# A change to a kernel

A Trainium2 kernel in raw Bass. Each change is traced through the code before it is run; then its result is given, and at the end why.

## The inputs

From the reference program:

~~~python
kernel_name = 'mk_prb_d2_jaxref_r8_3b51f5'
~~~

The reference program's inputs, by name, type and shape:

~~~text
L0_attn_x: float32 [1, 2048, 128]
L0_attn_gamma: float32 [128]
L0_attn_w_q: float32 [128, 1024]
L0_attn_w_kv: float32 [128, 2048]
L0_attn_null_kv: float32 [16, 4, 64]
L0_attn_q_scale: float32 [64]
L0_attn_k_scale: float32 [64]
L0_attn_w_out: float32 [1024, 128]
L0_ffn_ln_g: float32 [128]
L0_ffn_ln_b: float32 [128]
L0_ffn_Wr: float32 [128, 7]
L0_ffn_W1: float32 [7, 128, 512]
L0_ffn_W3: float32 [7, 128, 512]
L0_ffn_W2: float32 [7, 512, 128]
L0_ffn_W1s: float32 [128, 512]
L0_ffn_W3s: float32 [128, 512]
L0_ffn_W2s: float32 [512, 128]
L1_attn_W_q: float32 [128, 128]
L1_attn_b_q: float32 [128]
L1_attn_W_k: float32 [128, 128]
L1_attn_b_k: float32 [128]
L1_attn_W_v: float32 [128, 128]
L1_attn_b_v: float32 [128]
L1_attn_W_o: float32 [128, 128]
L1_attn_b_o: float32 [128]
L1_ffn_Wg: float32 [128, 8]
L1_ffn_W1: float32 [8, 128, 512]
L1_ffn_b1: float32 [8, 512]
L1_ffn_W2: float32 [8, 512, 128]
L1_ffn_b2: float32 [8, 128]
~~~

## The kernel

This version passes the check below. Parts that the changes do not touch are left out, as marked.

~~~python
from contextlib import ExitStack
from dataclasses import dataclass
import numpy as np
import concourse.bass as bass
from concourse import mybir
ALU = mybir.AluOpType
ACT = mybir.ActivationFunctionType
F32 = mybir.dt.float32
F16 = mybir.dt.float16
BF16 = mybir.dt.bfloat16
U32 = mybir.dt.uint32
I32 = mybir.dt.int32
AX_X = mybir.AxisListType.X
P = 128
# ... lines 15 to 17 left out
QW = 512
NQB = T // QW
TPQ = QW // P
# ... lines 21 to 30 left out
SLOTS = (ROUTED[0] * CAP0, ROUTED[1] * CAP1)
ZERO_W = 2048
# ... lines 33 to 36 left out
NULLS = 2
# ... lines 38 to 49 left out
def chain(eng, sem):
    count = [0]
    def link(ins):
        count[0] += 1
        ins.then_inc(sem, 1)
        eng.wait_ge(sem, count[0])
# ... lines 56 to 58 left out
def spread(items, first, last, slots):
    out = [[] for _ in range(slots)]
    n = last - first + 1
    for k, it in enumerate(items):
        out[first + k * n // len(items)].append(it)
    return out
def spread_weighed(items, costs, first, last, room):
# ... lines 66 to 68 left out
    for item, cost in zip(items, costs):
# ... lines 70 to 73 left out
        out[slot].append(item)
# ... lines 75 to 77 left out
def layer_norm(link, dve, src, dst, cen, sq, col, last, var_ready, rstd_ready, turn):
# ... lines 79 to 81 left out
    link(dve.tensor_tensor(cen, src, col[:, 1, :].unsqueeze(2).to_broadcast(wide), ALU.subtract))
# ... lines 83 to 86 left out
    last(dve.tensor_tensor(dst, cen, col[:, 4, :].unsqueeze(2).to_broadcast(wide), ALU.mult))
def pick_top(link, dve, logits, best, eq, cand, first, mask, expert_less):
    wide = [P, NT, E]
    link(dve.reduce_max(best, logits, AX_X))
    link(dve.tensor_tensor(eq, logits, best.unsqueeze(2).to_broadcast(wide), ALU.is_equal))
# ... lines 92 to 95 left out
    link(dve.tensor_tensor(mask, expert_less, first.unsqueeze(2).to_broadcast(wide), ALU.is_equal))
def prepare(nc, mem, layer, dram):
    routed = E - 1 if layer == 0 else E
    capacity = CAP0 if layer == 0 else CAP1
    with ExitStack() as ctx:
        def sb(name, shape, dt=F32):
            return ctx.enter_context(nc.sbuf_tensor(f"{name}_{layer}", shape, dt))
        def sem(name):
            return ctx.enter_context(nc.semaphore(f"{name}_{layer}"))
# ... lines 105 to 120 left out
        before = sb("before", [P, 2 * NT, E])
# ... lines 122 to 168 left out
        def _(sp):
# ... lines 170 to 178 left out
            else:
                sp.dma_start(b2[:, :], dram["b2_1"]).then_inc(consts_loaded, 16)
                sp.dma_start(b_o[:, :], dram["b_o"].to_broadcast([P, D])).then_inc(consts_loaded, 16)
# ... lines 182 to 184 left out
            if layer == 0:
# ... lines 186 to 191 left out
                for n in range(2):
                    rows = mem.expert_in[n][0:SLOTS[n], :].rearrange("r d -> (r d)").rearrange("(p a) -> p a", p=P)
                    for at in range(0, SLOTS[n], ZERO_W):
                        end = min(at + ZERO_W, SLOTS[n])
                        sp.dma_start(rows[:, at:end], zeros[:, 0:end - at]).then_inc(zeros_stored, 16)
                        fills += 1
                sp.wait_ge(zeros_stored, 16 * fills)
            else:
                sp.dma_start(mem.w_qkv1[:, :], dram["w_qkv1"]).then_inc(ahead_loaded, 16)
                sp.dma_start(mem.b_qkv1[:, :], dram["b_qkv1"].to_broadcast([P, 3 * P])).then_inc(ahead_loaded, 16)
# ... lines 202 to 205 left out
        def _(dve):
# ... lines 207 to 265 left out
            if layer == 1:
                link(dve.tensor_tensor(soft[:, :, :], logits[:, :, :], best1.unsqueeze(2).to_broadcast([P, NT, E]),
# ... lines 268 to 270 left out
            ediff, den, inv = small[:, 7, :], small[:, 8, :], small[:, 9, :]
            if layer == 0:
                link(dve.tensor_scalar(den, ediff, 1.0, None, ALU.add))
                link(dve.reciprocal(pair[:, 0, :], den))
                link(dve.tensor_tensor(pair[:, 1, :], ediff, pair[:, 0, :], ALU.mult))
            else:
                link(dve.reduce_sum(den, soft[:, :, :], AX_X))
                link(dve.reciprocal(pair[:, 0, :], den))
# ... lines 279 to 281 left out
                link(dve.reciprocal(inv, inv))
                link(dve.tensor_tensor(pair[:, :, :], pair[:, :, :], inv.unsqueeze(1).to_broadcast([P, 2, NT]), ALU.mult))
# ... lines 284 to 297 left out
            for k, first in enumerate((first1, first2)):
# ... lines 299 to 308 left out
            if layer == 1:
                link(dve.tensor_tensor(pos_t, mask_t, mem.weights[layer][:, :].unsqueeze(2).to_broadcast([P, 2 * NT, E]), ALU.mult))
# ... lines 311 to 314 left out
                link(dve.tensor_tensor(mem.acc[:, :, :], mem.acc[:, :, :],
                                       b_o[:, :].unsqueeze(1).to_broadcast([P, NT, D]), ALU.add))
# ... lines 317 to 333 left out
        def _(act):
            if layer == 0:
                act.wait_ge(consts_loaded, loads)
            for n in range(NQB):
                cols = slice(QW * n, QW * n + QW)
                act.wait_ge(tiles_turned, TPQ * n + TPQ)
                if layer == 0:
                    act.activation(mem.yaT[:, NULLS + QW * n:NULLS + QW * n + QW], turned[n][:, :], ACT.Copy, scale=vecs[:, 0:1]).then_inc(act_read, 1)
# ... lines 342 to 345 left out
            else:
                act.activation(soft[:, 0, :], small[:, 6, 0:E], ACT.Copy).then_inc(exp_ready, 1)
# ... lines 348 to 393 left out
def experts(nc, mem, layer, dram, beside=None):
    with ExitStack() as ctx:
        def sb(name, shape, dt=F32):
            return ctx.enter_context(nc.sbuf_tensor(f"f_{name}_{layer}", shape, dt))
        def sem(name):
            return ctx.enter_context(nc.semaphore(f"f_{name}_{layer}"))
        def banks(name, n):
            return [ctx.enter_context(nc.psum_tensor(f"f_{name}{k}_{layer}", [P, QW], F32)) for k in range(n)]
# ... lines 402 to 448 left out
        def is_final(i):
            return isinstance(i, int) and i == final
        def is_block(g):
            return not isinstance(g, int) or g < all_blocks
# ... lines 453 to 514 left out
        def _(pe):
            def turn_rows(i, n):
                k = n % 2
                pe.wait_ge(rows_loaded[k], i * (per * row_dmas) + (n // 2 + 1) * row_dmas)
                for c, (at, count) in enumerate(tiles):
                    mm = pe.transpose(ps_x[k][:, at:at + count], rows[k][0:count, c, :], mem.ident[0:count, 0:count])
# ... lines 521 to 529 left out
            def down(k, b, where, ready, free, after_tile=None):
                pe.wait_ge(hidden_ready, ready)
                pe.wait_ge(y_read, free)
                for at, count in where:
                    for f in range(FC):
                        mm = pe.matmul(ps_y[b][0:count, at:at + D], hidden[:, b, f, at:at + count],
# ... lines 536 to 598 left out
        def _(dve):
# ... lines 600 to 610 left out
            def take(b, done, before):
                dve.wait_ge(down_done, done)
                dve.wait_ge(stored[b], before)
                for here, there in ([(result[b][:, 0:whole, :], ps_y[b][:, 0:P * whole])] +
                                    ([(result[b][0:odd, whole:whole + 1, :], ps_y[b][0:odd, P * whole:P * whole + D])] if odd else [])):
                    ins = dve.tensor_copy(here.rearrange("p c d -> p (c d)"), there)
                ins.then_inc(y_read, 1)
# ... lines 618 to 621 left out
            def step(i, blocks):
                places = iter(range(2 * FC * blocks))
                def along(count):
                    for _ in range(count if beside and is_final(i) else 0):
                        beside.vector(dve, next(places), 2 * FC * blocks)
                for n in range(blocks):
                    g = i * step_blocks + n
                    for f in range(FC):
# ... lines 630 to 634 left out
                        if f == FC - 1 and n > 0:
                            take((n - 1) % 2, g + shared, i * (per * row_dmas) + ((n - 1) // 2 + 1) * row_dmas)
                along(TPQ)
                take((blocks - 1) % 2, g + (shared + 1), i * (per * row_dmas) + ((blocks - 1) // 2 + 1) * row_dmas)
# ... lines 639 to 653 left out
NS0 = len(SLOTS0)
KT0 = NT + 1
ENDS0 = [SLOTS0.index((qb, TPQ * qb + TPQ - 1)) for qb in range(NQB)]
# ... lines 657 to 660 left out
WINDOW = 32
WPC = QW // WINDOW
# ... lines 663 to 670 left out
EARLY_AT0 = {0: (17, 20), 1: (21, 28), 2: (29, NS0 - 1)}
MAX_AT0 = [[("late", c) for c in part] for part in spread(LATE0, 0, len(LATE0) - 1, NS0)]
for qb0, (begin, end) in EARLY_AT0.items():
    for slot0, part0 in enumerate(spread(EARLY0[qb0], begin, end, NS0)):
# ... lines 675 to 678 left out
SUM_AT0 = {2 * g + 3: g for g in range(NQB)}
NEWTON_AT0 = 9
NORM_AT0 = {10 + g: g for g in range(NQB)}
TRANS_AT0 = {12 + g: g for g in range(NQB)}
# ... lines 683 to 690 stand in the diff
    what: tuple
    at: int
    num: int
    acts: bool
    nth: int
    free: tuple
class Ring0:
    def __init__(self, last=None):
        self.at, self.counts = 0, [0, 0]
        self.last = list(last or [None] * RING0)
    def put(self, kind, what, acts=False):
        bank = self.at % RING0
        unit = Unit(kind, what, self.at, sum(self.counts), acts, self.counts[acts], self.last[bank])
        self.last[bank] = (acts, unit.nth)
        self.at += 1
        self.counts[acts] += 1
        return unit
    def skip(self):
        self.at += 1
    def carried(self):
        assert self.at % RING0 == 0
        return [(acts, nth - self.counts[acts]) for acts, nth in self.last]
def prologue0():
    ring = Ring0()
    out = [ring.put("qk", (0, u), True) for u in range(QK_UNITS0)]
    out += [ring.put("v", (0, u), True) for u in range(V_UNITS0)]
    out += [ring.put("trans", (0, k, g)) for g in range(NQB) for k in range(2)]
    out += [ring.put("nulls", (0, a)) for a in range(2)]
    for qb in range(NQB - 1):
        for n, c in enumerate(EARLY0[qb]):
            out += [ring.put("max", (0, a, c)) for a in range(2)]
            if n == 2 and qb > 0:
                out.append(ring.put("turn", (0, qb - 1)))
# ... lines 724 to 733 stand in the diff
        one, two = [], []
        if not tail:
            if more and s == NULLS_AT0:
                one += [ring.put("nulls", (x + 1, a)) for a in range(2)]
            for which, c in MAX_AT0[s]:
                if which == "late" or more:
                    one += [ring.put("max", ((x + (which == "early")), a, c)) for a in range(2)]
        if s in TURN_AT0 and not tail:
# ... lines 742 to 759 stand in the diff
        out.append((n, x, s, one, two))
    while ring.at % RING0:
        ring.skip()
    return out, ring
# ... lines 764 to 767 left out
def base0(i):
    pro, one, mid = [(sum(b.counts), *b.counts) for b in BASE0]
    if isinstance(i, int) and i == 0:
        return pro
    return tuple(i * m + (p + f - m) for p, f, m in zip(pro, one, mid))
def place0(kind, what, first, last):
    for _, _, _, one, two in slots0(first, last)[0]:
        for unit in one + two:
# ... lines 776 to 779 left out
def attention0(nc, mem, dram):
    with ExitStack() as ctx:
        def sb(name, shape, dt=F32):
            return ctx.enter_context(nc.sbuf_tensor(f"a0_{name}", shape, dt))
        def sem(name):
            return ctx.enter_context(nc.semaphore(f"a0_{name}"))
# ... lines 786 to 796 left out
        q_shift = [sb(f"q_shift{x}", [P, T], F16) for x in range(2)]
        k_shift = sb("k_shift", [P, P], F16)
        values = [sb(f"values{x}", [P, KT0, 2, DH0]) for x in range(2)]
        table = [sb(f"table{x}", [P, 2, TAB_W]) for x in range(2)]
# ... lines 801 to 807 stand in the diff
        neg_max = sb("neg_max", [P, 2 * TPQ], F16)
        max_row = [sb(f"max_row{k}", [2 * TPQ, P], F16) for k in range(2)]
        back = [mem.y, mem.hT[:, :].rearrange("p (t d) -> p t d", d=D)]
        ps_st = [ctx.enter_context(nc.psum_tensor(f"a0_st{k}", [P, 2, QW], F32)) for k in range(2)]
        ps_ot = ctx.enter_context(nc.psum_tensor("a0_ot", [P, QW], F32))
        ring = [ctx.enter_context(nc.psum_tensor(f"a0_ring{k}", [P, QW], F32)) for k in range(RING0)]
# ... lines 814 to 821 left out
        done_v = sem("done_v")
        done_a = sem("done_a")
        st_full = sem("st_full")
        exp_done = sem("exp_done")
# ... lines 826 to 831 stand in the diff
        sq_done = sem("sq_done")
        ss_done = sem("ss_done")
        newton_step = sem("newton_step")
        qn_done = sem("qn_done")
        hi_done = sem("hi_done")
# ... lines 837 to 842 stand in the diff
        def _(sp):
            def load_pair(x, pair):
                for a in range(2):
                    sp.dma_start(table[x][:, a, :], flat(dram["head_table"][bass.ds(2 * pair + a, 1), :, :])).then_inc(pair_loaded[x], 16)
# ... lines 847 to 850 left out
            def load_nulls(x, pair):
                sp.dma_start(values[x][0:NULLS, 0, :, :].rearrange("n a d -> n (a d)"),
                             flat(dram["null_v"][bass.ds(pair, 1), :, :])).then_inc(null_loaded[x], 16)
            def turn_row(x, qb):
# ... lines 855 to 860 stand in the diff
                    more = x == 0 or (x == 1 and not last)
                    if s == 0 and more:
# ... lines 863 to 879 stand in the diff
            sp.wait_ge(zeroed, ZEROED0)
            load_pair(0, 0)
            load_out(0, 0)
            for unit in prologue0()[0]:
                if unit.kind == "turn":
                    sp.wait_ge(done_v, unit.nth + 1)
                    turn_row(*unit.what)
                if unit.kind == "v" and unit.what[1] == 0:
                    sp.wait_ge(done_a, unit.nth + 1)
# ... lines 889 to 897 left out
        def _(pe):
            def free(unit, base):
                if unit.free is not None:
                    acts, nth = unit.free
                    pe.wait_ge(done_a if acts else done_v, base[1 + acts] + nth + 1)
            def put(unit, base, pair, i):
                kind, what, bank = unit.kind, unit.what, bank_of(unit)
                free(unit, base)
                if kind == "nulls":
# ... lines 907 to 912 left out
                    for t in range(NT):
                        mm = pe.matmul(bank[:, NULLS * t:NULLS * t + NULLS], q_hi[x % 2][rows, P * t:P * t + P],
                                       k_hi[x % 2][rows, 0:NULLS], start=True, stop=True)
                elif kind == "max":
# ... lines 917 to 920 left out
                    mm = pe.matmul(bank[:, 0:hi - lo], q_hi[x % 2][rows, P * qt:P * qt + P],
# ... lines 922 to 924 left out
                    if diag:
                        other = ring[(unit.at - 1) % RING0]
                        pe.matmul(other[:, hi - lo - P:hi - lo], mem.ident_b[:, :], mem.mask_qb[:, :],
                                  start=False, stop=True).then_inc(ring_full, 1)
                        mm = pe.matmul(bank[:, hi - lo - P:hi - lo], mem.ident_b[:, :], mem.mask_qb[:, :], start=False, stop=True)
                elif kind == "qk":
# ... lines 931 to 933 left out
                    for t in range(2):
                        at = NULLS + P * (2 * u + t)
                        mm = pe.matmul(bank[:, 2 * P * t:2 * P * t + 2 * P], mem.yaT[:, at:at + P], w_qkv[:, 0:2 * P],
                                       start=True, stop=True)
                elif kind == "v":
                    for n in range(TPQ * what[1], min(TPQ * what[1] + TPQ, KT0)):
                        at = P * (n % TPQ)
                        wide = min(P, KW - P * n)
                        mm = pe.matmul(bank[0:wide, at:at + P], mem.yaT[:, P * n:P * n + wide], w_qkv[:, 2 * P:3 * P],
                                       start=True, stop=True)
                elif kind == "trans":
                    _, k, g = what
                    pe.wait_ge(qn_done, pair * NQB + g + 1)
                    for j in range(TPQ):
                        mm = pe.transpose(bank[:, P * j:P * j + P], raw[:, TPQ * g + j, P * k:P * k + P], mem.ident[:, :])
                elif kind == "turn":
                    pe.wait_ge(neg_ready, pair * NQB + what[1] + 1)
                    mm = pe.transpose(bank[:, :].bitcast(F16)[0:2 * TPQ, 0:P], neg_max[:, :], mem.ident_h[:, :])
                elif kind == "den":
                    x, qb = what
                    end = ENDS0[qb]
                    pe.wait_ge(added, i * (2 * NS0) + NS0 * x + end + 1 - (NS0 if qb == NQB - 1 else 0))
                    pe.wait_ge(exp_done, i * (2 * NS0) + NS0 * x + end + 1 - (NS0 if qb == NQB - 1 else 0))
                    buf, c0 = end % NPROB, first_col0(0, TPQ - 1)
                    for a in range(2):
                        pe.matmul(bank[64 * a:64 * a + 64, :], ones[:, :], prob_sum[:, qb % 2, a, :], start=True, stop=False)
                    for a in range(2):
                        pe.matmul(bank[64 * a:64 * a + 64, QW - NULLS:QW], ones[:, :], prob[:, buf, a, 0:NULLS],
                                  start=False, stop=False)
                    for a in range(2):
                        mm = pe.matmul(bank[64 * a:64 * a + 64, c0:QW], ones[:, :], prob[:, buf, a, c0:QW],
# ... lines 965 to 971 stand in the diff
                    for j in range(TPQ):
                        mm = pe.matmul(bank[:, P * j:P * j + P], out_t[:, P * j:P * j + P], w_out[wx][:, :],
                                       start=True, stop=True)
                mm.then_inc(ring_full, 1)
            def scores(x, s):
# ... lines 977 to 980 left out
                def products(key, at, cols, diag):
                    keys = slice(P * key, P * key + P)
                    wide = cols.stop - cols.start
                    for n, (k, q) in enumerate(((k_hi, q_hi), (k_hi, q_lo), (k_lo, q_hi), (None, q_shift))):
# ... lines 985 to 1003 left out
            def weighted(x, s):
                qb, kb = SLOTS0[s]
                c0 = first_col0(qb, kb)
                end = kb == TPQ * qb + TPQ - 1
                if end:
                    for a in range(2):
                        pe.matmul(ps_ot[64 * a:64 * a + 64, QW - NULLS:QW], values[x][:, kb + 1, a, :],
                                  prob[:, s % NPROB, a, 0:NULLS], start=False, stop=False)
                for a in range(2):
                    mm = pe.matmul(ps_ot[64 * a:64 * a + 64, c0:QW], values[x][:, kb, a, :], prob[:, s % NPROB, a, c0:QW],
                                   start=kb == 0, stop=end)
                mm.then_inc(pv_done, 1)
            def step(i, first=False, last=False):
                base = base0(i)
                for n, x, s, one, two in slots0(first, last)[0]:
                    slots = i * (2 * NS0) + n
                    if x < 2:
# ... lines 1021 to 1024 left out
                        if n >= 2 or not first:
                            pe.wait_ge(exp_done, slots - 1)
                        scores(x, s)
                    for unit in one:
                        put(unit, base, 2 * i + unit.what[0], i)
                    if (n >= 2 or not first) and n < 2 * NS0 + 2:
                        px, ps = divmod(n - 2, NS0)
                        pe.wait_ge(exp_done, slots - 1)
                        if SLOTS0[ps][1] == 0 and not (first and n == 2):
                            qb = SLOTS0[ps][0]
                            pe.wait_ge(ot_read, i * (2 * NQB) + NQB * px + qb)
                        weighted(px % 2, ps)
                    for unit in two:
                        put(unit, base, 2 * i + unit.what[0], i)
            pe.wait_ge(zeroed, ZEROED0)
            for unit in prologue0()[0]:
                put(unit, (0, 0, 0), 0, None)
            step(0, first=True)
            with pe.Fori(1, PAIRS // 2 - 1) as i:
                step(i)
# ... lines 1045 to 1051 stand in the diff
                    u = what[1]
                    act.activation(raw[:, 2 * u:2 * u + 2, :].rearrange("p t c -> p (t c)"), bank[:, :], ACT.Copy).then_inc(done_a, 1)
                elif kind == "v":
                    x, u = what[0] % 2, what[1]
                    tiles = slice(TPQ * u, min(TPQ * u + TPQ, KT0))
                    rows = slice(0, P if u < V_UNITS0 - 1 else NULLS)
# ... lines 1058 to 1063 stand in the diff
                    act.activation(dst[x % 2][:, at + QW * g:at + QW * g + QW], bank[:, :], ACT.Copy,
                                   scale=mem.scales[:, k:k + 1]).then_inc(hi_done, 1)
            def squares(pair, g, taken):
                act.wait_ge(done_a, taken)
                if not (isinstance(pair, int) and pair == 0 and g < 2):
                    act.wait_ge(ss_done, pair * NQB + g - 1)
                act.activation(sq[:, g % 2, :, :], raw[:, TPQ * g:TPQ * g + TPQ, :], ACT.Square).then_inc(sq_done, 1)
            def step(i, first=False, last=False):
                base = base0(i)
# ... lines 1073 to 1078 stand in the diff
                        act.wait_ge(st_full, slots + 1)
                        if n >= NPROB or not first:
                            act.wait_ge(pv_done, slots - NPROB + 1)
                            act.wait_ge(added, slots - NPROB + 1)
                        for a in range(2):
                            at = r + TPQ * (NQB - 1)
                            e = act.activation(prob[:, s % NPROB, a, c0:QW], ps_st[s % 2][:, a, c0:QW], ACT.Exp,
                                               bias=table[x][:, a, at:at + 1])
                            if r == TPQ - 1:
                                e = act.activation(prob[:, s % NPROB, a, 0:NULLS], ps_st[s % 2][:, a, 0:NULLS], ACT.Exp,
# ... lines 1089 to 1095 stand in the diff
                        taken = place0("qk", (x + 1, 2 * g + 1), first, last).nth + 1
                        squares(2 * i + x + 1, g, base[2] + taken)
            act.wait_ge(zeroed, ZEROED0)
            for unit in prologue0()[0]:
                if unit.acts or unit.kind == "trans":
                    take(unit, (0, 0, 0))
                    if unit.kind == "qk" and unit.what[1] % 2 == 1:
                        squares(0, unit.what[1] // 2, unit.nth + 1)
# ... lines 1104 to 1108 left out
        def _(pool):
            def add(i, n, x, s, first, last):
                qb, kb = SLOTS0[s]
                r, c0 = kb - TPQ * qb, first_col0(qb, kb)
                slots = i * (2 * NS0) + n
# ... lines 1114 to 1117 left out
                pool.wait_ge(exp_done, slots + 1)
                if kb == 1:
                    if qb >= 2 or x == 1 or not first:
                        pool.wait_ge(pv_done, slots - s + ENDS0[(qb + 2) % NQB] + 1 - (NS0 if qb < 2 else 0))
                    before = prob[:, (s - 1) % NPROB, :, :]
                    if c0 > 0:
                        pool.tensor_tensor(into[:, :, 0:c0], before[:, :, 0:c0],
                                           ones[:, 0:1].unsqueeze(1).to_broadcast([P, 2, c0]), ALU.mult)
                    pool.tensor_tensor(into[:, :, c0:QW], before[:, :, c0:QW], here[:, :, c0:QW],
                                       ALU.add).then_inc(added, 2)
                else:
                    pool.wait_ge(added, slots)
                    pool.tensor_tensor(into[:, :, c0:QW], into[:, :, c0:QW], here[:, :, c0:QW],
                                       ALU.add).then_inc(added, 2 if r == TPQ - 2 else 1)
            def step(i, first=False, last=False):
                for n in range(2 * NS0):
                    add(i, n, n // NS0, n % NS0, first, last)
# ... lines 1135 to 1148 left out
            for k in range(2):
                weights = mem.weights[0][:, NT * k:NT * k + NT].unsqueeze(2).to_broadcast([P, NT, D])
# ... lines 1151 to 1159 left out
        def _(dve):
            def take(unit, base, pair, i):
                kind, what, bank = unit.kind, unit.what, bank_of(unit)
                dve.wait_ge(ring_full, base[0] + unit.num + 1)
                if kind == "nulls":
                    a = what[1]
                    dve.tensor_copy(maxima[:, :, a, :, 0:NULLS],
                                    bank[:, 0:NULLS * NT].rearrange("p (q j n) -> p q j n", q=NQB, j=TPQ)).then_inc(done_v, 1)
                elif kind == "max":
                    x, a, c = what
                    qt, n, lo, hi = CHUNKS[c]
                    at, count = NULLS + WPC * n, (hi - lo) // WINDOW
                    dve.reduce_max(maxima[:, qt // TPQ, a, qt % TPQ, at:at + count],
                                   bank[:, 0:hi - lo].rearrange("p (w k) -> p w k", k=WINDOW), AX_X).then_inc(done_v, 1)
                elif kind == "trans":
                    x, k, g = what
                    (hi, lo), at = (((q_hi, q_lo), 0), ((k_hi, k_lo), NULLS))[k]
                    cols = slice(at + QW * g, at + QW * g + QW)
                    dve.wait_ge(hi_done, pair * (2 * NQB) + 2 * g + k + 1)
                    dve.scalar_tensor_tensor(out=lo[x % 2][:, cols], in0=bank[:, :], scalar=mem.scales[:, k:k + 1],
                                             in1=hi[x % 2][:, cols], op0=ALU.mult, op1=ALU.subtract).then_inc(done_v, 1)
                elif kind == "turn":
                    qb = what[1]
# ... lines 1183 to 1190 stand in the diff
                    dve.tensor_tensor(acc, bank[:, :], acc, ALU.add).then_inc(done_v, 1)
            def negate(x, qb, pair, done):
                dve.wait_ge(done_v, done)
                count = NULLS + WPC * (qb + 1)
                at = KT0 + NW * qb
                lift = table[x][:, :, at:at + count].unsqueeze(2).to_broadcast([P, 2, TPQ, count])
                dve.tensor_tensor(level[:, :, :, 0:count], maxima[:, qb, :, :, 0:count], lift, ALU.add).then_inc(neg_step, 1)
                dve.wait_ge(neg_step, pair * NQB + qb + 1)
                dve.reduce_max(neg_max[:, :], level[:, :, :, 0:count].rearrange("p a j n -> p (a j) n"), AX_X,
# ... lines 1200 to 1219 left out
                    link(dve.tensor_tensor(square, square, half, ALU.mult))
                    link(dve.scalar_tensor_tensor(out=rnorm[:, :], in0=square, scalar=1.5, in1=rnorm[:, :],
                                                  op0=ALU.add, op1=ALU.mult))
            def normalise(pair, g):
# ... lines 1224 to 1245 stand in the diff
                    if s in NEG_AT0 and x < 2:
                        ahead, qb = NEG_AT0[s]
                        if more or not ahead:
                            top = max(u.nth for u in one if u.kind == "max")
                            negate((x + ahead) % 2, qb, 2 * i + x + ahead, base[1] + top + 1)
                    for unit in two:
                        if not unit.acts:
                            if unit.kind == "out" and first and unit.what == (0, 0):
                                dve.wait_ge(combined, 4)
                            take(unit, base, 2 * i + unit.what[0], i)
                    if more and s in SUM_AT0:
                        sums(2 * i + x + 1, SUM_AT0[s])
                    if more and s == NEWTON_AT0:
                        inverse_roots(2 * i + x + 1)
                    if more and s in NORM_AT0:
# ... lines 1261 to 1270 left out
            for unit in prologue0()[0]:
                if not unit.acts:
                    take(unit, (0, 0, 0), 0, 0)
                    if unit.kind == "max" and unit.what[1] == 1:
                        for qb in range(NQB - 1):
                            if unit.what[2] == EARLY0[qb][-1]:
                                negate(0, qb, 0, unit.nth + 1)
# ... lines 1278 to 1300 left out
def units1(first, last):
    at = TURNS_BEFORE1 if first else 0
    for n in range(2 * NS1 + (2 if last else 0)):
        x, s = divmod(n, NS1)
        more = x == 0 or (x == 1 and not last)
        if x == 2:
            pairs = []
        elif s < LATE_SLOTS1:
            pairs = [(x, c) for c in LATE1[2 * s:2 * s + 2]]
        else:
            pairs = [(1 - x, c) for c in EARLY1[2 * (s - LATE_SLOTS1):2 * (s - LATE_SLOTS1) + 2]] if more else []
        one, two = [], []
        for where, pair in zip((one, two), pairs):
            where.append(("max", pair, at if where is one else None))
        if pairs:
            at += 2
        if s in TURN_AT1 and x < 2:
            ahead, qb = TURN_AT1[s]
            if not (first and n == 0) and (more or not ahead):
                one.append(("turn", (x + ahead, qb), at))
                at += 1
        if pairs:
            two[0] = ("max", pairs[1], at)
            at += 2
        if s in OUT_AT1 and not (first and n < NS1 and s == 1):
            t, qb = OUT_AT1[s]
            two.append(("out", (x, t, qb), at))
            at += 2 if n == 1 else 1
        if last and n in TRANS_AT1:
            two.append(("trans", TRANS_AT1[n], at))
            at += 1
        if last and n in PROJ_AT1:
            two.append(("proj", PROJ_AT1[n], at))
            at += 1
        yield n, x, s, one, two, at
RING_STEP1 = [u[-1] for u in units1(False, False)][-1]
assert RING_STEP1 == [u[-1] for u in units1(True, False)][-1] and RING_STEP1 % RING1 == 0
def project1(nc, mem, dram, parts, values_all):
    with ExitStack() as ctx:
        def sb(name, shape, dt=F32):
            return ctx.enter_context(nc.sbuf_tensor(f"p1_{name}", shape, dt))
        def sem(name):
            return ctx.enter_context(nc.semaphore(f"p1_{name}"))
# ... lines 1344 to 1428 left out
def attention1(nc, mem, dram, out):
    with ExitStack() as outer:
        parts = nc.dram_tensor("parts1", (2, PARTS, P, T), BF16).ap()
# ... lines 1432 to 1436 left out
def first_memory1(ctx, nc):
# ... lines 1438 to 1445 left out
    own.ps_mx = [ctx.enter_context(nc.psum_tensor(f"a1_mx{k}", [P, QW], F32)) for k in range(2)]
# ... lines 1447 to 1457 left out
def load_operands1(sp, own, parts, x, g):
    for a in range(2):
# ... lines 1460 to 1462 left out
        for n in range(2):
            sp.dma_start(own.qs[x][at + 16 * n:at + 16 * n + 16, :],
                         part(0, n).to_broadcast([2, DH1, T])).then_inc(own.loaded[x], 16)
# ... lines 1466 to 1470 left out
        for n, (pq, pk) in enumerate(((0, 2), (2, 0))):
# ... lines 1472 to 1492 left out
def max_reduce1(dve, own, a, c, bank, full, wanted, done):
    qt, n, lo, hi = CHUNKS[c]
    dve.wait_ge(full, wanted)
    dve.reduce_max(own.maxima[:, qt // TPQ, a, qt % TPQ, n:n + 1], bank[:, 0:hi - lo], AX_X).then_inc(done, 1)
class FirstMaxima:
# ... lines 1498 to 1511 left out
    def pairs(self, unit, units):
        return list(enumerate(EARLY1))[len(EARLY1) * unit // units:len(EARLY1) * (unit + 1) // units]
# ... lines 1514 to 1525 left out
def attend1(nc, mem, dram, out, parts, values_all, own):
    with ExitStack() as ctx:
        def sb(name, shape, dt=F32):
            return ctx.enter_context(nc.sbuf_tensor(f"a1_{name}", shape, dt))
        def sem(name):
            return ctx.enter_context(nc.semaphore(f"a1_{name}"))
# ... lines 1532 to 1535 left out
        rden = sb("rden", [P, TPQ, H1])
# ... lines 1537 to 1542 left out
        ps_ot = ctx.enter_context(nc.psum_tensor("a1_ot", [P, QW], F32))
        ring = own.ps_mx + [ctx.enter_context(nc.psum_tensor("a1_mx2", [P, QW], F32))]
# ... lines 1545 to 1549 left out
        pv_done = sem("pv_done")
        ot_read = sem("ot_read")
# ... lines 1552 to 1559 left out
        def bank_of(at):
            return ring[at % RING1]
# ... lines 1562 to 1567 left out
        def _(sp):
# ... lines 1569 to 1574 left out
            def step(i, first=False, last=False):
                base = RING_STEP1 * i
                for n, x, s, one, two, _ in units1(first, last):
                    for kind, what, at in one + two:
# ... lines 1579 to 1585 left out
                    if s == 0 and not (first and x == 0) and x < (1 if last else 2):
                        sp.wait_ge(exp_done, i * (4 * NS1) + 2 * NS1 * x)
                        load_operands1(sp, own, parts, 1 - x, 2 * i + x + 1)
                        sp.wait_ge(pv_done, i * (2 * NS1) + NS1 * x)
# ... lines 1590 to 1598 left out
        def _(pool):
            gather(pool, mem, 1, back, gathered)
            weights = mem.weights[1][:, :].unsqueeze(2).to_broadcast([P, CHOICES, D])
# ... lines 1602 to 1607 left out
        def _(pe):
# ... lines 1609 to 1630 left out
            def weighted(i, n, x, s):
                qb, m = SLOTS1[s]
                pe.wait_ge(exp_done, i * (4 * NS1) + 2 * n + 2)
                for a in range(2):
                    for k in range(2):
                        c0 = starts(s)[k]
                        rows = slice(64 * a + 32 * k, 64 * a + 32 * k + 32)
                        mm = pe.matmul(ps_ot[rows, c0:QW], values[x][:, 2 * m + k, a, :], prob[:, n % 2, k, a, c0:QW],
                                       start=(m == 0), stop=(m == TPQ * (qb + 1) // 2 - 1))
                mm.then_inc(pv_done, 1)
            def outputs(i, t, qb, at, base, size):
                pe.wait_ge(ring_done, base + at - 2)
                pe.wait_ge(ot_read, 2 * NQB * i + t)
# ... lines 1644 to 1647 left out
            def units(i, base, x, some, n):
                nonlocal turned_at
                for kind, what, at in some:
# ... lines 1651 to 1656 left out
                    elif kind == "turn":
                        turn(at, base, 2 * NQB * i + NQB * what[0] + what[1], base + at - 2)
                    elif kind == "out":
                        outputs(i, NQB * x + what[1], what[2], at, base, 2 if n == 1 else 1)
                    elif kind == "trans":
# ... lines 1662 to 1667 left out
                    elif kind == "proj":
# ... lines 1669 to 1673 left out
            def step(i, first=False, last=False):
                base = RING_STEP1 * i
                for n, x, s, one, two, _ in units1(first, last):
                    for k, some in enumerate((one, two)):
# ... lines 1678 to 1686 left out
                    if n <= 2 * NS1 and not (first and n == 0):
                        px, ps = divmod(n - 1, NS1)
                        if SLOTS1[ps][1] == 0 and not (first and n == 1):
                            pe.wait_ge(ot_read, 2 * NQB * i + NQB * (px % 2) + SLOTS1[ps][0])
# ... lines 1691 to 1699 left out
        def _(act):
            def take_out(i, n, qb):
                act.wait_ge(pv_done, i * (2 * NS1) + n)
                act.activation(sums[:, qb % 2, :], ps_ot[:, :], ACT.Copy).then_inc(ot_read, 1)
            def step(i, first=False, last=False):
                for n in range(2 * NS1):
                    s = n % NS1
                    qb, m = SLOTS1[s]
                    for k in range(2):
                        c0 = starts(s)[k]
                        act.wait_ge(st_full, i * (4 * NS1) + 2 * n + k + 1)
                        if k == 0 and (n >= 2 or not first):
                            act.wait_ge(pv_done, i * (2 * NS1) + n - 1)
                        act.activation(prob[:, n % 2, k, :, c0:QW], ps_st[k][:, :, c0:QW], ACT.Exp,
                                       scale=SCALE1).then_inc(exp_done, 1)
                    if m == 0 and not (first and n == 0):
                        take_out(i, n, (qb - 1) % NQB)
                if last:
                    take_out(i, 2 * NS1, LAST_QB)
# ... lines 1719 to 1723 left out
        def _(dve):
# ... lines 1725 to 1734 left out
            def units(i, base, x, some, n):
                for kind, what, at in some:
# ... lines 1737 to 1739 left out
                    elif kind == "turn":
                        qb = what[1]
                        turn(qb, 2 * i + what[0] + (1 if qb >= 2 else 0), at, base)
                    elif kind == "out":
# ... lines 1744 to 1749 left out
                    elif kind == "trans":
                        dve.wait_ge(ring_full, base + at + 1)
                        dve.tensor_copy(normed_t[:, :], bank_of(at)[:, :]).then_inc(ring_done, 1)
                    elif kind == "proj":
# ... lines 1754 to 1758 left out
            def normalise(qb, taken):
# ... lines 1760 to 1762 left out
                dve.reciprocal(rden[:, :, :], view[:, :, :, DH1]).then_inc(fin_step, 1)
                dve.wait_ge(fin_step, qb + 1)
                dve.tensor_tensor(normed[:, :, :].rearrange("p t (h f) -> p t h f", f=DH1), view[:, :, :, 0:DH1],
                                  rden[:, :, :].unsqueeze(3).to_broadcast([P, TPQ, H1, DH1]), ALU.mult).then_inc(norm_ready, 1)
            def step(i, first=False, last=False):
                base = RING_STEP1 * i
                for n, x, s, one, two, after in units1(first, last):
                    units(i, base, x, one, n)
                    for unit in two:
# ... lines 1772 to 1784 left out
def build(nc, dram, out, phases="0af1AFs"):
    mem = Memory()
    with ExitStack() as ctx:
        def sb(name, shape, dt=F32):
            return ctx.enter_context(nc.sbuf_tensor(name, shape, dt))
# ... lines 1790 to 1797 left out
        mem.expert_in = [nc.dram_tensor(f"expert_in{n}", (SLOTS[n] + 2 * T, D), F32).ap() for n in range(2)]
        mem.expert_out = [nc.dram_tensor(f"expert_out{n}", (SLOTS[n], D), F32).ap() for n in range(2)]
# ... lines 1800 to 1900 left out
def kernel(**inputs):
# ... lines 1902 to 1906 left out
    for name, a in every.items():
        a = np.ascontiguousarray(a)
        arrays[f"in_{name}"] = a
        dram[name] = nc.dram_tensor(f"in_{name}", a.shape, mybir.dt.from_np(a.dtype), kind="ExternalInput").ap()
    out = nc.dram_tensor("out_0", (T, D), F32, kind="ExternalOutput").ap()
# ... lines 1912 to 1914 left out
~~~

## The check

Each version is built for the chip and then run in the instruction-level simulator with its race detector on. The run must end, and the outputs must be finite and agree with the reference within bounds. A version can fail by a data race, a semaphore race, a deadlock, NaN or inf, wrong values, a read of memory that it has not written, or a refusal by the build. The simulator fills memory that was never written with NaN and refuses most reads of bytes that still belong to an earlier tile. The race detector takes semaphore waits and drains, with what follows from them, as order. Queue order serves between TensorE's matmuls and transposes, except in the row-tile case below; on another engine it does not order a compute instruction's write after an earlier compute instruction's read, whatever the distance. It also counts as data races, when nothing orders them, two engines on one PSUM bank and 32-partition quadrant, reads included; two matmuls from different row tiles of one tiling mode into one bank and quadrant; and two Pool instructions in which different Q7 cores both read or both write the same 16 partitions, the cores being counted from each operand's start partition. A wait on an engine's compute instruction covers its earlier compute instructions. Most reads of SBUF or PSUM bytes last written under another tensor's name are refused, padding included.

## Change 1, to the kernel above

~~~diff
--- before.py
+++ after.py
@@ -683,8 +683,12 @@
 NEG_AT0 = {len(LATE0) - 1: (0, NQB - 1)} | {end: (1, qb) for qb, (_, end) in EARLY_AT0.items()}
 TURN_AT0 = {1: (0, 2), 17: (0, NQB - 1), 22: (1, 0), 30: (1, 1)}
 DEN_AT0 = {(end + 2) % NS0: qb for qb, end in enumerate(ENDS0)}
-SCALE_AT0 = {(end + 3) % NS0: qb for qb, end in enumerate(ENDS0)}
-OUT_AT0 = {(end + 4) % NS0: qb for qb, end in enumerate(ENDS0)}
+TAKE_AT0 = {(end + 3) % NS0: qb for qb, end in enumerate(ENDS0)}
+INVERT_AT0 = {(end + 4) % NS0: qb for qb, end in enumerate(ENDS0)}
+SPREAD_AT0 = {(end + 5) % NS0: qb for qb, end in enumerate(ENDS0)}
+SCALE_AT0 = {(end + 6) % NS0: qb for qb, end in enumerate(ENDS0)}
+OUT_AT0 = {(end + 7) % NS0: qb for qb, end in enumerate(ENDS0)}
+TAIL0 = 7
 @dataclass
 class Unit:
     kind: str
@@ -724,10 +728,12 @@
     while ring.at % RING0:
         ring.skip()
     return out, ring
+def is_born(x, qb, first):
+    return not (first and x == 0) if qb == NQB - 1 else x < 2
 def slots0(first, last):
     ring = Ring0(CARRIED0[0] if first else CARRIED0[1])
     out = []
-    for n in range(2 * NS0 + (4 if last else 0)):
+    for n in range(2 * NS0 + (TAIL0 if last else 0)):
         x, s = divmod(n, NS0)
         tail = x == 2
         more = not tail and not (last and x == 1)
@@ -742,18 +748,17 @@
             ahead, qb = TURN_AT0[s]
             if more or not ahead:
                 one.append(ring.put("turn", (x + ahead, qb)))
-        unborn = first and x == 0 and s < 4
-        if s in DEN_AT0 and unborn:
+        if s in DEN_AT0 and not is_born(x, DEN_AT0[s], first):
             ring.skip()
         elif s in DEN_AT0:
-            one.append(ring.put("den", (x, DEN_AT0[s])))
+            one.append(ring.put("den", (x, DEN_AT0[s]), True))
         if more and s < QK_UNITS0:
             two.append(ring.put("qk", (x + 1, s), True))
         if more and s in V_AT0:
             two.append(ring.put("v", (x + 1, V_AT0[s]), True))
         if more and s in TRANS_AT0:
             two += [ring.put("trans", (x + 1, k, TRANS_AT0[s])) for k in range(2)]
-        if s in OUT_AT0 and unborn:
+        if s in OUT_AT0 and not is_born(x, OUT_AT0[s], first):
             ring.skip()
         elif s in OUT_AT0:
             two.append(ring.put("out", (x, OUT_AT0[s])))
@@ -801,7 +806,12 @@
         prob = sb("prob", [P, NPROB, 2, QW])
         prob_sum = sb("prob_sum", [P, 2, 2, QW])
         ones = sb("ones", [P, DH0])
+        den = sb("den", [P, QW])
+        den_rows = sb("den_rows", [2 * TPQ, P])
+        rden_rows = sb("rden_rows", [2 * TPQ, P])
+        rden_wide = nc.dram_tensor("rden_wide", (2, QW), F32).ap()
         rden = sb("rden", [P, QW])
+        out_raw = [sb(f"out_raw{k}", [P, QW]) for k in range(2)]
         out_t = sb("out_t", [P, QW])
         maxima = sb("maxima", [P, NQB, 2, TPQ, NW])
         level = sb("level", [P, 2, TPQ, NW])
@@ -826,6 +836,11 @@
         pv_done = sem("pv_done")
         added = sem("added")
         ot_read = sem("ot_read")
+        den_turned = sem("den_turned")
+        inverted = sem("inverted")
+        rden_stored = sem("rden_stored")
+        rden_loaded = sem("rden_loaded")
+        scaled = sem("scaled")
         cleared = sem("cleared")
         neg_step = sem("neg_step")
         neg_ready = sem("neg_ready")
@@ -837,6 +852,8 @@
         block = ctx.enter_context(nc.Block())
         def bank_of(unit):
             return ring[unit.at % RING0]
+        def is_past(count):
+            return not (isinstance(count, int) and count <= 0)
         def outs_before(x, qb):
             return NQB * x + (qb if qb < NQB - 1 else -1)
         @block.sync
@@ -855,6 +872,18 @@
                 for a in range(2):
                     sp.dma_start(q_shift[x][64 * a:64 * a + 1, QW * qb:QW * qb + QW].rearrange("o (t p) -> o t p", p=P),
                                  max_row[qb % 2][TPQ * a:TPQ * a + TPQ, :]).then_inc(row_loaded[qb], 16)
+            def turn_den():
+                for a in range(2):
+                    sp.dma_start(den_rows[TPQ * a:TPQ * a + TPQ, :],
+                                 den[64 * a:64 * a + 1, :].rearrange("o (t p) -> o t p", p=P)).then_inc(den_turned, 16)
+            def store_inverse(count):
+                sp.wait_ge(inverted, count + 1)
+                sp.dma_start(rden_wide.rearrange("a (t p) -> (a t) p", p=P), rden_rows[:, :]).then_inc(rden_stored, 16)
+            def spread_inverse(count):
+                sp.wait_ge(rden_stored, 16 * count + 16)
+                for a in range(2):
+                    sp.dma_start(rden[64 * a:64 * a + 64, :],
+                                 rden_wide[a:a + 1, :].to_broadcast([64, QW])).then_inc(rden_loaded, 16)
             def step(i, first=False, last=False):
                 full, base_v, base_a = base0(i)
                 for n, x, s, one, two in slots0(first, last)[0]:
@@ -863,17 +892,24 @@
                         if not (first and x == 0):
                             sp.wait_ge(exp_done, i * (2 * NS0) + NS0 * x)
                         load_pair(1 - x, 2 * i + x + 1)
+                    if s in INVERT_AT0 and is_born(x, INVERT_AT0[s], first):
+                        store_inverse(i * (2 * NQB) + outs_before(x, INVERT_AT0[s]))
+                    if s in SPREAD_AT0 and is_born(x, SPREAD_AT0[s], first):
+                        spread_inverse(i * (2 * NQB) + outs_before(x, SPREAD_AT0[s]))
                     for unit in one + two:
                         if unit.kind == "turn":
                             sp.wait_ge(done_v, base_v + unit.nth + 1)
                             turn_row(unit.what[0] % 2, unit.what[1])
+                        if unit.kind == "den":
+                            sp.wait_ge(done_a, base_a + unit.nth + 1)
+                            turn_den()
                         if unit.kind == "v" and unit.what[1] == 0:
                             sp.wait_ge(done_a, base_a + unit.nth + 1)
                             load_nulls(unit.what[0] % 2, 2 * i + x + 1)
                         if unit.kind == "v" and unit.what[1] == V_UNITS0 - 1 and not last:
                             sp.wait_ge(ring_full, full + unit.num + 1)
                             sp.dma_start(w_qkv[:, :], flat(dram["w_qkv"][bass.ds(2 * i + x + 2, 1), :, :])).then_inc(w_loaded, 16)
-                    if s == 3 and more:
+                    if s == TAIL0 and more:
                         if not (first and x == 0):
                             sp.wait_ge(ring_full, full + place0("out", (x, NQB - 1), first, last).num + 1)
                         load_out(1 - x, 2 * i + x + 1)
@@ -965,7 +1001,7 @@
                                        start=False, stop=True)
                 elif kind == "out":
                     x, qb = what
-                    pe.wait_ge(ot_read, i * (2 * NQB) + outs_before(x, qb) + 1)
+                    pe.wait_ge(scaled, i * (2 * NQB) + outs_before(x, qb) + 1)
                     wx = (x - (qb == NQB - 1)) % 2
                     if qb == 0:
                         pe.wait_ge(wo_loaded[wx], 16 * i + 16)
@@ -1045,7 +1081,12 @@
             step(PAIRS // 2 - 1, last=True)
         @block.scalar
         def _(act):
-            def take(unit, base):
+            def take_out(qb, slots, count):
+                act.wait_ge(pv_done, slots)
+                if is_past(count - 1):
+                    act.wait_ge(scaled, count - 1)
+                act.activation(out_raw[qb % 2][:, :], ps_ot[:, :], ACT.Copy).then_inc(ot_read, 1)
+            def take(unit, base, count=0):
                 kind, what, bank = unit.kind, unit.what, bank_of(unit)
                 act.wait_ge(ring_full, base[0] + unit.num + 1)
                 if kind == "qk":
@@ -1058,6 +1099,10 @@
                     count = tiles.stop - tiles.start
                     act.activation(values[x][rows, tiles, :, :].rearrange("p t a d -> p (t a d)"), bank[rows, 0:P * count],
                                    ACT.Copy).then_inc(done_a, 1)
+                elif kind == "den":
+                    if is_past(count):
+                        act.wait_ge(den_turned, 32 * count)
+                    act.activation(den[:, :], bank[:, :], ACT.Copy).then_inc(done_a, 1)
                 elif kind == "trans":
                     x, k, g = what
                     dst, at = ((q_hi, 0), (k_hi, NULLS))[k]
@@ -1073,6 +1118,8 @@
                 for n, x, s, one, two in slots0(first, last)[0]:
                     slots = i * (2 * NS0) + n
                     more = x == 0 or (x == 1 and not last)
+                    if s in TAKE_AT0 and is_born(x, TAKE_AT0[s], first):
+                        take_out(TAKE_AT0[s], slots - 2, i * (2 * NQB) + outs_before(x, TAKE_AT0[s]))
                     if x < 2:
                         qb, kb = SLOTS0[s]
                         c0, r = first_col0(qb, kb), kb - TPQ * qb
@@ -1089,7 +1136,9 @@
                                                    bias=table[x][:, a, at + 1:at + 2])
                         e.then_inc(exp_done, 1)
                     for unit in one + two:
-                        if unit.acts or unit.kind == "trans":
+                        if unit.kind == "den":
+                            take(unit, base, i * (2 * NQB) + outs_before(*unit.what))
+                        elif unit.acts or unit.kind == "trans":
                             take(unit, base)
                     if more and s in SQUARE_AT0:
                         g = SQUARE_AT0[s]
@@ -1183,8 +1232,6 @@
                     if not (isinstance(pair, int) and pair == 0 and qb < 2):
                         dve.wait_ge(row_loaded[(qb + 2) % NQB], 32 * pair + (32 if qb >= 2 else 0))
                     dve.tensor_copy(max_row[qb % 2][:, :], bank[:, :].bitcast(F16)[0:2 * TPQ, 0:P]).then_inc(done_v, 1)
-                elif kind == "den":
-                    dve.reciprocal(rden[:, :], bank[:, :]).then_inc(done_v, 1)
                 elif kind == "out":
                     qb = what[1]
                     acc = mem.acc[:, TPQ * qb:TPQ * qb + TPQ, :].rearrange("p t d -> p (t d)")
@@ -1224,22 +1271,22 @@
                 rows = raw[:, TPQ * g:TPQ * g + TPQ, :].rearrange("p t (g d) -> p t g d", d=DH0)
                 r = rnorm[:, 4 * TPQ * g:4 * TPQ * (g + 1)].rearrange("p (t g) -> p t g", g=4)
                 dve.tensor_tensor(rows, rows, r.unsqueeze(3).to_broadcast([P, TPQ, 4, DH0]), ALU.mult).then_inc(qn_done, 1)
-            def scale_out(i, x, qb, slots, den_done):
-                dve.wait_ge(pv_done, slots)
-                dve.wait_ge(done_v, den_done)
-                dve.tensor_tensor(out_t[:, :], ps_ot[:, :], rden[:, :], ALU.mult).then_inc(ot_read, 1)
+            def invert(count):
+                dve.wait_ge(den_turned, 32 * count + 32)
+                dve.reciprocal(rden_rows[:, :], den_rows[:, :]).then_inc(inverted, 1)
+            def scale_out(qb, count):
+                dve.wait_ge(rden_loaded, 32 * count + 32)
+                dve.wait_ge(ot_read, count + 1)
+                dve.tensor_tensor(out_t[:, :], out_raw[qb % 2][:, :], rden[:, :], ALU.mult).then_inc(scaled, 1)
             def step(i, first=False, last=False):
                 base = base0(i)
-                dens = {}
                 for n, x, s, one, two in slots0(first, last)[0]:
                     slots = i * (2 * NS0) + n
                     more = x == 0 or (x == 1 and not last)
-                    for unit in one + two:
-                        if unit.kind == "den":
-                            dens[unit.what] = base[1] + unit.nth + 1
-                    if s in SCALE_AT0 and (x, SCALE_AT0[s]) in dens:
-                        qb = SCALE_AT0[s]
-                        scale_out(i, x, qb, slots - 2, dens[x, qb])
+                    if s in INVERT_AT0 and is_born(x, INVERT_AT0[s], first):
+                        invert(i * (2 * NQB) + outs_before(x, INVERT_AT0[s]))
+                    if s in SCALE_AT0 and is_born(x, SCALE_AT0[s], first):
+                        scale_out(SCALE_AT0[s], i * (2 * NQB) + outs_before(x, SCALE_AT0[s]))
                     for unit in one:
                         if not unit.acts:
                             take(unit, base, 2 * i + unit.what[0], i)
~~~

### Trace

1. Hunks in the diff's order.
- Schedule: `SCALE_AT0` and `OUT_AT0` move to end+6 and end+7. TAKE, INVERT and SPREAD slots and `TAIL0 = 7` are new.
- `is_born`; the tail of `slots0` grows from 4 to 7; "den" becomes an `acts` unit in the ring; `unborn` is replaced.
- New SBUF `den`, `den_rows`, `rden_rows`, `out_raw[2]`, and DRAM `rden_wide`.
- New semaphores `den_turned`, `inverted`, `rden_stored`, `rden_loaded`, `scaled`; helper `is_past`.
- SP: `turn_den`, `store_inverse`, `spread_inverse`; `load_out` moves from s=3 to s=7.
- PE: "out" waits `scaled` instead of `ot_read`.
- ACT: `take_out` copies `ps_ot`, and a "den" branch copies a ring bank.
- DVE: the "den" reciprocal goes; `invert` and a new `scale_out` arrive.

2. Slot numbers. With NQB=4 and TPQ=4 (query block qb has 4(qb+1) key tiles, so NS0=40), `ENDS0` is 3, 11, 23, 39. For qb 0,1,2,3: DEN 5,13,25,1; TAKE 6,14,26,2; INVERT 7,15,27,3; SPREAD 8,16,28,4; SCALE 9,17,29,5; OUT 10,18,30,6. Keys do not repeat inside any one dictionary. `outs_before` gives c = 0,1,2 for x=0, then 3 for qb 3 at x=1, 4 for x=1 qb 0, and 7 for (2,3). At x=0 of a later step it gives 8i-1. The sequence is gapless.

3. Unborn and tail. In the first step at x=0, qb 3 is unborn, so den at s=1 and out at s=6 are skipped. Does the tail create a false qb 0? At x=2, s=5 matches DEN for qb 0, but `x < 2` is false, so it is skipped; take at s=6 likewise. Tail n=80..86 reaches OUT of qb 3 at s=6. Skips advance `ring.at` in the first step exactly as puts do elsewhere, so the bank sequence agrees.

4. Ring accounting. "den" is put in `one`, before "qk" and "v" in `two`. ACT walks `one + two`, so its `done_a` increments follow `nth`. Trans units signal `hi_done` on ACT and `done_v` on DVE, as their put (acts False) requires. PE's `free` waits `done_a if acts`, so the next writer of den's bank waits for ACT's copy. DVE tests `not unit.acts`, so den is no longer taken there. `squares` takes its count from `place0(...).nth`, which now includes dens. The bank closes.

5. `ps_ot`: ACT reads where DVE read before. At n=6, `take_out` waits `pv_done` ≥ 4, meaning slots 0..3. PE weights slot 3 at n=5. Slot 4 (kb=0) waits `ot_read` ≥ 1, which ACT gives at n=6 before exp of slot 6. PE's requirement at n=6 is `exp_done` ≥ 5, already issued by ACT. So no cycle, and no PSUM overlap. In the middle, x=0 s=2 waits 80i, which PE reached at s=1; in the tail n=82 waits 80i+80, from weighted at n=81.

6. `out_raw`: does take c overwrite what scale c-2 reads? Parity of c equals parity of qb (c=3 is qb 3, c=4 is qb 0). `act.wait_ge(scaled, count - 1)` demands scales 0..c-2. For c=0 and 1 there is none to wait for, and `is_past` skips them. For c=4 at s=6 it asks `scaled` ≥ 3, given at s=29 of the previous pair. The read waits `ot_read` ≥ c+1.

7. `den` and `den_rows`. ACT copies all 128 partitions of the bank, then SP waits `done_a` and moves rows 0 and 64, each [1,4,128] into four partitions; `turn_row` uses the mirrored shape. Overwriting `den` for c waits `den_turned` ≥ 32c, both DMAs of c-1. Overwriting `den_rows` for c: is the reciprocal c-1 finished? SP ran `store_inverse(c-1)` first, with `wait_ge(inverted, c)`; tightest is c=3 stored at s=3 and c=4 turned at s=5. The same wait shows the DVE passed its `den_turned` wait for c-1, so increments of c cannot fill it.

8. `rden_rows`, `rden_wide`, `rden` are all single-buffered. `invert(c)` is issued on DVE after `scale_out(c-1)`: s=5 before s=7 at the closest. Scale c-1 waited `rden_loaded` ≥ 32c, which follows both spread DMAs, themselves issued after `rden_stored`. Thus store c-1 has finished reading `rden_rows` and spread c-1 has finished reading `rden_wide` before invert c. SP's wait on `inverted` ≥ c+1 covers the earlier scale as well, so store c and spread c cannot hit live readers. The DRAM store-to-load order rests on the semaphore wait; the Trainium skill's DMA page says DMAs on one queue are not ordered otherwise, and `sp.wait_ge(rden_stored, 16 * count + 16)` supplies that wait. Counts 16 and 32 match one and two DMAs.

9. Values. Row 4a+t holds columns 128t..128t+127 of head a; the DRAM view `(a t) p` restores [2,512], and each row is broadcast to 64 partitions from 64a. The denominators were already equal over those 64 rows through `ones`. All columns are therefore covered.

10. `out_t`: does scale c overwrite while PE's out c-1 reads? DVE took out c-1 at end+7 (s=6 for qb 3), waiting `ring_full`, before scale of qb 0 at s=9. PE reads after `scaled` ≥ c+1.

11. `load_out` at s=7 waits for out (x,3), put at s=6; it overwrites `w_out[1-x]`, whose last user has wx=(x-1)%2=1-x. The first use of the new weights is qb 0 of the next x at s=10, and PE waits `wo_loaded`. In the first step x=0 the guard avoids `place0` on the missing unit.

12. Deadlock around the chain at the wrap. PE den s=1, ACT copy s=1, SP turn s=1, DVE invert s=3, SP store s=3, spread s=4, DVE scale s=5, PE out s=6, DVE take s=6, SP load_out s=7 after store of qb 0. That store needs invert at DVE s=7, which comes after take s=6. Each wait names an earlier slot or an earlier place in the same slot; SP's turn units at 1, 17, 22, 30 sit outside the blocking pairs. No cycle shows.

13. Legality. ACT may read PSUM and write fp32 SBUF; DVE's `scale_out` has two SBUF inputs both from partition 0; no DMA touches PSUM. New SBUF is 2+0.5+0.5+4 = 7 KiB; the total cannot be formed. Five semaphores are added, and the left-out ones cannot be counted.

14. The riskiest access is the single-buffered `rden_wide`/`rden` reuse, closed by `sp.wait_ge(inverted, count + 1)` with DVE's `rden_loaded` wait ahead of it. No printed line leaves a fault; the unseen space total is what remains. The forecast is a pass.

Verdict before the run: it passes the check (chance of passing: 85 in 100).

### Result

The version passed the check. It also gave the right result on a Trainium2 chip.

## Why change 1 passed

A near version deadlocked:

~~~text
DeadlockException: Deadlock detected!
simulate(): machine quiescent with 6 timeline(s) still parked — deadlock:
  The program has branches, so an instruction said to be still to come may never run.
  Core 0: PE is stuck at I-8223 (EventSemaphore, just before kernel.py:995): a0_added (Sem152) is 320 and must be >= 324. Everything found on this core that adds to it has run; PL I-11158 (TensorTensor, kernel.py:1179) is the last in program order.
[cut]
~~~

From that version to this one:

~~~diff
--- before.py
+++ after.py
@@ -730,5 +730,5 @@
     return out, ring
 def is_born(x, qb, first):
-    return not (first and x == 0 and qb == NQB - 1)
+    return not (first and x == 0) if qb == NQB - 1 else x < 2
 def slots0(first, last):
     ring = Ring0(CARRIED0[0] if first else CARRIED0[1])
~~~

The easiest place to break was the longer tail. `range(2 * NS0 + (TAIL0 if last else 0))` now runs n = 80 to 86, so x = 2 meets s = 5, where `DEN_AT0` holds qb 0. With the old tail of 4 it stopped at s = 3. No x = 2 query block 0 exists, and `x < 2` in `is_born` turns its den into `ring.skip()`.

The near version's test excluded only the first step's qb 3 at x = 0, so it put a den of (2, 0). PE then ran `pe.wait_ge(added, i * (2 * NS0) + NS0 * x + end + 1 - ...)`. The message's 320 is four steps of 80, so the last step has i = 3, and 240 + 80 + 3 + 1 = 324, the value demanded. Pool adds only for `range(2 * NS0)`, so `added` stays at 320 and PE parks. The phantom unit is thus pinned by the number itself.

The real x = 2 unit, qb 3, asks 240 + 80 + 39 + 1 - 40 = 320, which is met. The deciding rule comes from the code: a wait must not exceed the increments that will ever be issued. The message shows that count as final.

The trace in hindsight. The forecast was right, and step 3 decided it: it asked about a false qb 0 in the tail and closed it with `x < 2`.

Step 12 is false in "SP's turn units at 1, 17, 22, 30 sit outside the blocking pairs": slot 1 is also a den slot, `DEN_AT0` (39 + 2) % 40 = 1. It does no harm, since the turn is put before the den and both SP and PE walk that order.

Steps 2 and 3 rested on left-out values (four query blocks, 40 slots); 320 and 324 agree with them. Step 13's left-out space and semaphore totals are settled by the pass. Step 14 named the `rden_wide` and `rden` reuse as riskiest, while the near version failed at step 3's place.

To carry over. When a software pipeline's drain is lengthened, list every slot-keyed unit that the added tail slots newly reach, and check each one's wait total against the increments the producing engine still issues.
